# A change to a kernel

A Trainium2 kernel in raw Bass. Each change is traced through the code before it is run; then its result is given, and at the end why.

## The inputs

From the reference program:

~~~python
kernel_name = 'mk_xattn_ffn_d1_seqx_r8_c3c947'
~~~

The reference program's inputs, by name, type and shape:

~~~text
x: float32 [16, 128, 256]
ctx_2048: float32 [16, 128, 256]
L0_xattn_time_decay: float32 [256]
L0_xattn_time_first: float32 [256]
L0_ffn_W1: float32 [1024, 256]
L0_ffn_W2: float32 [256, 1024]
~~~

## The kernel

This version passes the check below. Lines that stand in the diff are not repeated here, as marked.

~~~python
from contextlib import ExitStack
import concourse.bass as bass
from concourse import mybir
P = 128
EPS = 1e-5
Q_SCALE = 0.1
Q_MAX = 32767.0
Q_MIN = -32768.0
ALU = mybir.AluOpType
ACT = mybir.ActivationFunctionType
F32 = mybir.dt.float32
I16 = mybir.dt.int16
U16 = mybir.dt.uint16
I32 = mybir.dt.int32
F16 = mybir.dt.float16
BF16 = mybir.dt.bfloat16
Z_SCALE = 2048.0
A_SCALE = 16.0
AX_X = mybir.AxisListType.X
def build_wkv_ffn(nc, x, ctx_v, time_decay, time_first, w1, w2, out):
    NB, T, C = x.shape
    F = w1.shape[0]
    CH = C // P
    FT = F // P
    SIZES = (2, 4, 4, 4, 2)
    G = len(SIZES)
    STARTS = [sum(SIZES[:g]) for g in range(G)]
# ... lines 28 to 38 stand in the diff
        return tile[:, 0:2 * SIZES[g] * T]
    def as_steps(view):
        return view.rearrange("p (a b t) -> p a b t", a=2, t=T)
    AT = dict(turn_y=0, turn_z=4, turn_second=1, turn_first=6,
# ... lines 43 to 55 stand in the diff
        def psum(name, shape):
            return ctx.enter_context(nc.psum_tensor(name, shape, F32))
        def sem(name):
            return ctx.enter_context(nc.semaphore(name))
        ident = sb("ident", [P, P])
        xs = sb("xs", [P, NB, C])
        ev_nat = sb("ev_nat", [P, NB, C])
        e_nat = sb("e_nat", [P, NB, C])
        w1_nat = sb("w1_nat", [P, FT, C])
        w2_nat = sb("w2_nat", [P, CH, F])
        w1T = sb("w1T", [P, CH, F])
        w2T = sb("w2T", [P, FT, C])
        w1Tb = sb("w1Tb", [P, CH, F], BF16)
        w2Tb = sb("w2Tb", [P, FT, C], BF16)
        low_bits = sb("low_bits", [P, 2])
        ones = sb("ones", [P, P])
        n_inexact = sb("n_inexact", [P, 1])
        inexact = sb("inexact", [1, 1], I32)
        out_scale = sb("out_scale", [P, 1])
        par = sb("par", [P, 2, CH])
        par_t = sb("par_t", [P, 3, CH])
        decay = sb("decay", [P, CH])
        em = sb("em", [P, CH])
        eu = sb("eu", [P, CH])
        keep = sb("keep", [P, 2 * GT])
        decay_row = sb("decay_row", [P, CH, 2 * GT])
        minus_half = sb("minus_half", [P, GB])
        st1 = sb("st1", [P, NB, 6])
        mv1 = sb("mv1", [P, NB, 2])
        ve1 = sb("ve1", [P, NB])
        rstd1 = sb("rstd1", [P, NB])
        nmr1 = sb("nmr1", [P, NB])
        st2 = sb("st2", [P, NB, 6])
        mv2 = sb("mv2", [P, NB, 2])
        ve2 = sb("ve2", [P, NB])
# ... lines 91 to 99 stand in the diff
        z = sb("z", [P, GB, C])
# ... lines 101 to 110 stand in the diff
        ps_h = psum("ps_h", [P, 2, GT])
        ps_o = psum("ps_o", [P, GB, C])
        x_in = [sem(f"x_in{g}") for g in range(G)]
        v_in = [sem(f"v_in{g}") for g in range(G)]
        par_in = sem("par_in")
        w1_in = sem("w1_in")
        w2_in = sem("w2_in")
        out_done = [sem(f"out_done{p}") for p in range(2)]
        consts_filled = sem("consts_filled")
        ident_ready = sem("ident_ready")
        keep_ready = sem("keep_ready")
        par_steps = sem("par_steps")
        signs_ready = sem("signs_ready")
        coeffs_ready = sem("coeffs_ready")
        decay_ready = sem("decay_ready")
        stats1 = sem("stats1")
        aggr1 = sem("aggr1")
        var1_ready = sem("var1_ready")
        rstd1_ready = sem("rstd1_ready")
        nmr1_ready = sem("nmr1_ready")
        e_ready = sem("e_ready")
        ev_ready = sem("ev_ready")
        wkv_turned = sem("wkv_turned")
        scanned = sem("scanned")
        ee_ready = sem("ee_ready")
# ... lines 136 to 141 stand in the diff
        x1_ready = sem("x1_ready")
        stats2 = sem("stats2")
        aggr2 = sem("aggr2")
        var2_ready = sem("var2_ready")
        rstd2_ready = sem("rstd2_ready")
        z_ready = sem("z_ready")
        z_turned = sem("z_turned")
        zT_ready = sem("zT_ready")
        w_turned = sem("w_turned")
        w_copied = sem("w_copied")
        w_rounded = sem("w_rounded")
        bits_ready = sem("bits_ready")
        bits_summed = sem("bits_summed")
        inexact_ready = sem("inexact_ready")
        zT_hi_ready = sem("zT_hi_ready")
        zT_lo_ready = sem("zT_lo_ready")
        hi_by_pool = sem("hi_by_pool")
# ... lines 159 to 169 stand in the diff
        ps_free = [ps_h[:, 0, :], ps_h[:, 1, :],
                   ps_o[:, 0:2, :].rearrange("p b c -> p (b c)"), ps_o[:, 2:4, :].rearrange("p b c -> p (b c)")]
        def weight_step(n):
            if n < 4:
                h, q = n // 2, n % 2
                src = [w1_nat[:, 4 * q + i, h * P:(h + 1) * P] for i in range(4)]
                return src, w1T[:, h, 4 * q * P:(4 * q + 4) * P]
            m = n - 4
            src = [w2_nat[:, d, (2 * m + i) * P:(2 * m + i + 1) * P] for i in range(2) for d in range(CH)]
            return src, w2T[:, 2 * m:2 * m + 2, :].rearrange("p f c -> p (f c)")
        block = ctx.enter_context(nc.Block())
        @block.sync
        def _(sp):
            for g in range(G):
                b = batches(g)
                sp.dma_start(xs[:, b, :], x[b].rearrange("b t c -> t b c")).then_inc(x_in[g], 16)
                if g == 0:
                    sp.dma_start(par[:, 0, :], time_decay.rearrange("(h p) -> p h", p=P),
                                 allow_slow_non_contiguous=True).then_inc(par_in, 16)
                    sp.dma_start(par[:, 1, :], time_first.rearrange("(h p) -> p h", p=P),
                                 allow_slow_non_contiguous=True).then_inc(par_in, 16)
                sp.dma_start(ev_nat[:, b, :], ctx_v[b].rearrange("b t c -> t b c")).then_inc(v_in[g], 16)
                if g == 1:
                    sp.dma_start(w1_nat[:], w1.rearrange("(f p) c -> p f c", p=P)).then_inc(w1_in, 16)
                    sp.dma_start(w2_nat[:], w2.rearrange("(d p) f -> p d f", p=P)).then_inc(w2_in, 16)
            for g in range(G):
                sp.wait_ge(sum_ready, g + 1)
                sp.dma_start(out[batches(g)].rearrange("b t c -> t b c"),
                             out_sb[:, g % 2, 0:SIZES[g]]).then_inc(out_done[g % 2], 16)
            for p in range(2):
                sp.wait_ge(out_done[p], 16 * len(range(p, G, 2)))
        @block.gpsimd
        def _(pool):
            PL.memset(ident[:], 0.0).then_inc(consts_filled, 1)
            PL.memset(minus_half[:], -0.5).then_inc(consts_filled, 1)
            PL.memset(keep[:], 1.0).then_inc(consts_filled, 1)
            PL.memset(ones[:], 1.0).then_inc(consts_filled, 1)
            pool.wait_ge(consts_filled, 4)
            PL.memset(keep[:].rearrange("p (n t) -> p n t", t=T)[:, :, 0:1], 0.0).then_inc(keep_ready, 1)
            PL.affine_select(out=ident[:], in_=ident[:], compare_op=ALU.not_equal, fill=1.0, base=0,
                             pattern=[[-1, P]], channel_multiplier=1).then_inc(ident_ready, 1)
            def root1(g):
                pool.wait_ge(var1_ready, g + 1)
                PL.tensor_tensor(rstd1[:, batches(g)], ve1[:, batches(g)], minus_half[:, 0:SIZES[g]],
                                 ALU.pow).then_inc(rstd1_ready, 1)
            def times_v(g):
                b = batches(g)
                pool.wait_ge(e_ready, g + 1)
                pool.wait_ge(v_in[g], 16)
                PL.tensor_tensor(ev_nat[:, b, :], e_nat[:, b, :], ev_nat[:, b, :], ALU.mult).then_inc(ev_ready, 1)
            def root2(g):
# ... lines 221 to 269 stand in the diff
                a.wait_ge(signs_ready, 3)
                S.activation(par_t[:, 0, :], par_t[:, 0, :], ACT.Exp).then_inc(par_steps, 1)
                a.wait_ge(par_steps, 1)
                S.activation(decay[:], par_t[:, 0, :], ACT.Exp, scale=-1.0).then_inc(coeffs_ready, 1)
                S.activation(em[:], par_t[:, 1, :], ACT.Exp, scale=-1.0).then_inc(coeffs_ready, 1)
                S.activation(eu[:], par_t[:, 2, :], ACT.Exp).then_inc(coeffs_ready, 1)
            def exp_k(g):
                a.wait_ge(nmr1_ready, g + 1)
                for b in range(STARTS[g], STARTS[g] + SIZES[g]):
                    last = S.activation(e_nat[:, b, :], xs[:, b, :], ACT.Exp,
                                        scale=rstd1[:, b:b + 1], bias=nmr1[:, b:b + 1])
                last.then_inc(e_ready, 1)
            def scaled_copy(g, h):
                a.wait_ge(scanned, CH * g + h + 1)
                if g == 0 and h == 0:
                    a.wait_ge(coeffs_ready, 3)
                if g >= 1:
                    a.wait_ge(numden_ready, CH * (g - 1) + h + 1)
                S.activation(pair(ee[h], g), pair(wkv_banks(g, h), g), ACT.Copy,
# ... lines 289 to 299 stand in the diff
            def copy_z(g):
                a.wait_ge(z_turned, g + 1)
                if g >= 2:
                    a.wait_ge(h_ready, FT * (g - 1))
                S.activation(pair(zT[g % 2], g), pair(ps_yz, g), ACT.Copy,
# ... lines 305 to 353 stand in the diff
                        if f == AT["scale_second"]:
                            scaled_copy(g + 2, 1)
                        if f == AT["guess"]:
                            S.preload_act_table_set("natural_log_exp_and_others")
# ... lines 358 to 364 stand in the diff
                v.wait_ge(source_ready, source_count)
                for b in range(STARTS[g], STARTS[g] + SIZES[g]):
                    last = V.bn_stats(st[:, b, :], xs[:, b, :])
                last.then_inc(stats, 1)
                v.wait_ge(stats, g + 1)
                for b in range(STARTS[g], STARTS[g] + SIZES[g]):
                    last = V.bn_aggr(mv[:, b, :], st[:, b, :])
                last.then_inc(aggr, 1)
                v.wait_ge(aggr, g + 1)
                V.tensor_scalar(ve[:, batches(g)], mv[:, batches(g), 1], EPS, None,
                                ALU.add).then_inc(var_ready, 1)
            def statistics1(g):
                statistics(g, x_in[g], 16, st1, mv1, ve1, stats1, aggr1, var1_ready)
            def statistics2(g):
                statistics(g, x1_ready, g + 1, st2, mv2, ve2, stats2, aggr2, var2_ready)
            def shift1(g):
                b = batches(g)
                v.wait_ge(rstd1_ready, g + 1)
                V.scalar_tensor_tensor(out=nmr1[:, b], in0=mv1[:, b, 0], scalar=-1.0, in1=rstd1[:, b],
                                       op0=ALU.mult, op1=ALU.mult).then_inc(nmr1_ready, 1)
            def signs():
                v.wait_ge(par_in, 32)
                V.tensor_scalar(par_t[:, 0, :], par[:, 0, :], 30.0, None, ALU.min).then_inc(signs_ready, 1)
                V.tensor_scalar(par_t[:, 1, :], par[:, 1, :], 0.0, None, ALU.max).then_inc(signs_ready, 1)
                V.tensor_scalar(par_t[:, 2, :], par[:, 1, :], 0.0, None, ALU.min).then_inc(signs_ready, 1)
            def decay_rows():
                v.wait_ge(keep_ready, 1)
                v.wait_ge(coeffs_ready, 3)
                for h in range(CH):
# ... lines 394 to 405 stand in the diff
                v.wait_ge(inexact_ready, 1)
                V.tensor_copy(inexact[:], n_inexact[0:1, :]).then_inc(inexact_ready, 1)
                V.tensor_scalar(out_scale[:], n_inexact[:], 0.0, 1.0 - 1.0 / A_SCALE,
                                ALU.is_gt, ALU.mult).then_inc(inexact_ready, 1)
                v.wait_ge(inexact_ready, 3)
                V.tensor_scalar(out_scale[:], out_scale[:], 1.0 / A_SCALE, None,
                                ALU.add).then_inc(inexact_ready, 1)
                v.wait_ge(inexact_ready, 4)
            def scan(g, h):
                v.wait_ge(wkv_turned, CH * g + h + 1)
                V.tensor_tensor_scan(pair(state[h], g), pair(decay_row[:, h, :], g),
                                     pair(wkv_banks(g, h), g), 0.0,
                                     ALU.mult, ALU.add).then_inc(scanned, 1)
# ... lines 419 to 448 stand in the diff
                V.tensor_tensor(own, own, pair(ps_yz, g), ALU.subtract).then_inc(x1_ready, 1)
            def normalise2(g):
                v.wait_ge(rstd2_ready, g + 1)
                if g >= 1:
                    v.wait_ge(z_turned, g)
                for i in range(SIZES[g]):
                    b = STARTS[g] + i
                    last = V.tensor_scalar(z[:, i, :], xs[:, b, :], mv2[:, b, 0:1], rstd2[:, b:b + 1],
                                           ALU.subtract, ALU.mult)
                last.then_inc(z_ready, 1)
            def z_low(g):
                v.wait_ge(zT_hi_ready, g + 1)
                if g >= 2:
# ... lines 462 to 492 stand in the diff
                if g >= 2:
                    v.wait_ge(out_done[g % 2], 16 * (g // 2))
                V.scalar_tensor_tensor(out=out_sb[:, g % 2, 0:SIZES[g]].rearrange("p b c -> p (b c)"),
                                       in0=ps_o[:, 0:SIZES[g]].rearrange("p b c -> p (b c)"),
                                       scalar=out_scale[:],
                                       in1=xs[:, batches(g), :].rearrange("p b c -> p (b c)"),
                                       op0=ALU.mult, op1=ALU.add).then_inc(sum_ready, 1)
            signs()
            statistics1(0)
            shift1(0)
            statistics1(1)
            decay_rows()
            shift1(1)
            scan(0, 0)
            scan(0, 1)
            combine(0, 0)
            combine(0, 1)
            statistics1(2)
            shift1(2)
            scan(1, 0)
            newton_step(0)
            divide(0)
            statistics1(3)
            shift1(3)
            combine(1, 0)
            add_attention(0)
            statistics2(0)
            scan(1, 1)
            statistics1(4)
# ... lines 522 to 528 stand in the diff
            divide(1)
# ... lines 530 to 542 stand in the diff
                        if f == AT["add_attention"]:
                            add_attention(g + 1)
                            statistics2(g + 1)
                        if f == AT["normalise"]:
                            normalise2(g + 1)
                        if f == AT["z_low"]:
                            z_low(g + 1)
                    if g + 2 < G:
                        if f == AT["combine_first"]:
                            combine(g + 2, 0)
                        if f == AT["scan_second"]:
                            scan(g + 2, 1)
                        if f == AT["combine_second"]:
                            combine(g + 2, 1)
                        if f == AT["newton"]:
                            newton_step(g + 2)
                        if f == AT["divide"]:
# ... lines 560 to 569 stand in the diff
            def turn_wkv(g, h):
                u = CH * g + h
                if u >= 2:
                    pe.wait_ge(scanned, u if u > 2 else 1)
                    pe.wait_ge(ee_ready, u if u > 2 else 1)
                pe.wait_ge(ev_ready, g + 1)
                to = as_steps(pair(wkv_banks(g, h), g))
                for a, src in enumerate((ev_nat, e_nat)):
                    for i in range(SIZES[g]):
                        last = PE.transpose(to[:, a, i, :], src[:, STARTS[g] + i, h * P:(h + 1) * P],
                                            ident[:])
                last.then_inc(wkv_turned, 1)
            def turn_weights(n):
                if n == 0:
                    pe.wait_ge(w1_in, 16)
                if n == 4:
                    pe.wait_ge(w2_in, 16)
                if n >= 4:
                    pe.wait_ge(w_copied, n - 3)
                for i, src in enumerate(weight_step(n)[0]):
                    last = PE.transpose(ps_free[n % 4][:, i * P:(i + 1) * P], src, ident[:])
                last.then_inc(w_turned, 1)
            def turn_y(g):
                pe.wait_ge(y_ready, g + 1)
                if g >= 1:
                    pe.wait_ge(zT_ready, g)
                y = as_steps(pair(y_neg, g))
                for i in range(SIZES[g]):
                    for h in range(CH):
                        to = i * C + h * P
                        last = PE.transpose(ps_yz[:, to:to + P], y[:, h, i, :], ident[:])
                last.then_inc(y_turned, 1)
            def turn_z(g):
                pe.wait_ge(x1_ready, g + 1)
                pe.wait_ge(z_ready, g + 1)
                to = as_steps(pair(ps_yz, g))
                for h in range(CH):
                    for i in range(SIZES[g]):
                        last = PE.transpose(to[:, h, i, :], z[:, i, h * P:(h + 1) * P], ident[:])
                last.then_inc(z_turned, 1)
            def ask_weights():
                pe.wait_ge(w_copied, 8)
                pe.wait_ge(bits_ready, 2)
                PE.matmul(ps_free[0][:, 0:2], ones[:], low_bits[:], start=True,
                          stop=True).then_inc(bits_summed, 1)
                pe.wait_ge(w_rounded, 2)
                pe.wait_ge(inexact_ready, 2)
                return pe.value_load(inexact[0:1, 0:1])
            def hidden(g, f, split):
                n = FT * g + f
# ... lines 620 to 629 stand in the diff
                    gt = SIZES[g] * T
                    last = PE.matmul(ps_h[:, n % 2, 0:gt], weights[:, h, f * P:(f + 1) * P],
                                     part[g % 2][:, h * gt:(h + 1) * gt],
                                     start=(k == 0), stop=(k == len(products) - 1))
                last.then_inc(h_ready, 1)
            def project(g, f, split):
# ... lines 636 to 646 stand in the diff
                last.then_inc(act_used, 1)
            def feed_forward(split):
                for g in range(G):
                    for f in range(FT):
                        hidden(g, f, split)
                        if g + 1 < G:
                            if f == AT["turn_y"]:
                                turn_y(g + 1)
                            if f == AT["turn_z"]:
                                turn_z(g + 1)
                        if g + 2 < G and f == AT["turn_second"]:
                            turn_wkv(g + 2, 1)
                        if g + 3 < G and f == AT["turn_first"]:
                            turn_wkv(g + 3, 0)
                        if n_of(g, f) >= LAG:
                            project(*before(g, f, LAG), split)
                for f in range(FT - LAG, FT):
                    project(G - 1, f, split)
# ... lines 665 to 679 stand in the diff
            with pe.If(changed):
                feed_forward(split=False)
            with pe.Else():
                feed_forward(split=True)
_INS = ["x", "ctx_2048", "L0_xattn_time_decay", "L0_xattn_time_first", "L0_ffn_W1", "L0_ffn_W2"]
def kernel(**inputs):
    import numpy as _np
    import concourse.bacc as _bacc
    from concourse import mybir as _mybir
    from concourse.bass_utils import run_bass_kernel_spmd as _run
    nc = _bacc.Bacc("TRN2", target_bir_lowering=False, num_devices=1)
    arrays, args = {}, []
    for name in _INS:
        a = _np.ascontiguousarray(inputs[name])
        arrays[f"in_{name}"] = a
        args.append(nc.dram_tensor(f"in_{name}", a.shape, _mybir.dt.from_np(a.dtype), kind="ExternalInput").ap())
    shape = arrays["in_x"].shape
    args.append(nc.dram_tensor("out_dram", shape, _mybir.dt.float32, kind="ExternalOutput").ap())
    build_wkv_ffn(nc, *args)
    r = _run(nc, [arrays], core_ids=[0])
    return r.results[0]["out_dram"]
~~~

## The check

Each version is built for the chip and then run in the instruction-level simulator with its race detector on. The run must end, and the outputs must be finite and agree with the reference within bounds. A version can fail by a data race, a semaphore race, a deadlock, NaN or inf, wrong values, a read of memory that it has not written, or a refusal by the build. The simulator fills memory that was never written with NaN and refuses most reads of bytes that still belong to an earlier tile.

## Change 1, to the kernel above

~~~diff
--- before.py
+++ after.py
@@ -28,11 +28,14 @@
     GB = max(SIZES)
     GT = GB * T
     assert T == P and GT == 512 and CH == 2 and w2.shape == (C, F) and sum(SIZES) == NB
-    A_BUF = 7
-    Q_BUF = 4
+    A_BUF = 4
+    Q_BUF = 3
+    PAIRS = FT // 2
+    GELU_LAG = 1
+    HIGH_LAG = 2
+    LOW_LAG = 3
     LAG = 5
-    POOL_HIGH = (0, 1, 2, 3, 4, 5, 6, 7)
-    ACT_QUANT = (0, 1, 2, 3, 4, 5, 6, 7)
+    POOL_HIGH = (0, 1, 2, 3)
     def batches(g):
         return slice(STARTS[g], STARTS[g] + SIZES[g])
     def pair(tile, g):
@@ -43,13 +46,17 @@
               add_attention=1, normalise=3, z_low=7, combine_first=2, scan_second=2, combine_second=4,
               newton=6, divide=7, scan_first=7,
               scale_first=0, scale_second=3, guess=5, copy_z=5,
-              root=2, z_high=6)
+              root=2, product=6, z_high=6)
     def n_of(g, f):
         return FT * g + f
     def before(g, f, k):
         return (FT * g + f - k) // FT, (FT * g + f - k) % FT
-    def done_by(owned, n):
-        return sum(m % FT in owned for m in range(n + 1))
+    def pair_at(g, f, lag):
+        n = FT * g + f - lag
+        return (n // FT, n % FT // 2) if 0 <= n < FT * G and n % 2 else None
+    def done_by(owned, m):
+        return sum(i % PAIRS in owned for i in range(m + 1))
+    TAIL = max(GELU_LAG, HIGH_LAG, LOW_LAG) + 1
     with ExitStack() as ctx:
         def sb(name, shape, dt=F32):
             return ctx.enter_context(nc.sbuf_tensor(name, shape, dt))
@@ -91,9 +98,7 @@
         rstd2 = sb("rstd2", [P, NB])
         state = [sb(f"state{h}", [P, 2 * GT]) for h in range(CH)]
         ee = [sb(f"ee{h}", [P, 2 * GT]) for h in range(CH)]
-        num = sb("num", [P, CH * GT])
-        den = sb("den", [P, CH * GT])
-        log_den = sb("log_den", [P, CH * GT])
+        numden = sb("numden", [P, CH, 2 * GT])
         rden = sb("rden", [P, CH * GT])
         newton = sb("newton", [P, CH * GT])
         y_neg = sb("y_neg", [P, CH * GT])
@@ -101,10 +106,10 @@
         zT = [sb(f"zT{p}", [P, CH * GT]) for p in range(2)]
         zT_hi = [sb(f"zT_hi{p}", [P, CH * GT], F16) for p in range(2)]
         zT_lo = [sb(f"zT_lo{p}", [P, CH * GT], F16) for p in range(2)]
-        hq = sb("hq", [P, Q_BUF, GT], I16)
-        act = sb("act", [P, A_BUF, GT])
-        act_hi = sb("act_hi", [P, A_BUF, GT], F16)
-        act_lo = sb("act_lo", [P, A_BUF, GT], F16)
+        hq = sb("hq", [P, Q_BUF, 2 * GT], I16)
+        act = sb("act", [P, A_BUF, 2 * GT])
+        act_hi = sb("act_hi", [P, A_BUF, 2 * GT], F16)
+        act_lo = sb("act_lo", [P, A_BUF, 2 * GT], F16)
         out_sb = sb("out_sb", [P, 2, GB, C])
         ps_wkv = psum("ps_wkv", [P, 2 * GT])
         ps_yz = psum("ps_yz", [P, 2 * GT])
@@ -136,6 +141,7 @@
         numden_ready = sem("numden_ready")
         log_ready = sem("log_ready")
         rden_ready = sem("rden_ready")
+        product_ready = sem("product_ready")
         newton_ready = sem("newton_ready")
         y_ready = sem("y_ready")
         y_turned = sem("y_turned")
@@ -159,11 +165,16 @@
         hi_by_dve = sem("hi_by_dve")
         act_lo_ready = sem("act_lo_ready")
         h_ready = sem("h_ready")
-        hq_by_dve = sem("hq_by_dve")
-        hq_by_act = sem("hq_by_act")
+        hq_ready = sem("hq_ready")
         act_ready = sem("act_ready")
         act_used = sem("act_used")
         sum_ready = sem("sum_ready")
+        def halves(tile, g):
+            return pair(tile, g).rearrange("p (h n) -> p h n", h=CH)
+        def nums(g):
+            return numden[:, :, 0:SIZES[g] * T]
+        def dens(g):
+            return numden[:, :, SIZES[g] * T:2 * SIZES[g] * T]
         def wkv_banks(g, h):
             return ps_yz if (g, h) == (0, 1) else ps_wkv
         V, S, PL, PE = nc.vector, nc.scalar, nc.gpsimd, nc.tensor
@@ -221,49 +232,60 @@
                 pool.wait_ge(var2_ready, g + 1)
                 PL.tensor_tensor(rstd2[:, batches(g)], ve2[:, batches(g)], minus_half[:, 0:SIZES[g]],
                                  ALU.pow).then_inc(rstd2_ready, 1)
-            def round_weights():
-                pool.wait_ge(w_copied, 4)
-                PL.tensor_scalar(w1Tb[:], w1T[:], 1.0, 1.0, ALU.mult, ALU.mult).then_inc(w_rounded, 1)
-                pool.wait_ge(w_copied, 8)
-                PL.tensor_scalar(w2Tb[:], w2T[:], 1.0, 1.0, ALU.mult, ALU.mult).then_inc(w_rounded, 1)
+            def round_weights(k):
+                full, rounded = ((w1T, w1Tb), (w2T, w2Tb))[k]
+                pool.wait_ge(w_copied, 4 * (k + 1))
+                PL.tensor_scalar(rounded[:], full[:], 1.0, 1.0, ALU.mult, ALU.mult).then_inc(w_rounded, 1)
             def z_high(g):
                 pool.wait_ge(zT_ready, g + 1)
                 if g >= 2:
                     pool.wait_ge(h_ready, FT * (g - 1))
                 PL.tensor_scalar(pair(zT_hi[g % 2], g), pair(zT[g % 2], g), 1.0, 1.0,
                                  ALU.mult, ALU.mult).then_inc(zT_hi_ready, 1)
-            def high_part(g, f):
-                n = FT * g + f
-                pool.wait_ge(act_ready, n + 1)
-                if n >= A_BUF:
-                    pool.wait_ge(act_used, n - A_BUF + 1)
-                t = slice(0, SIZES[g] * T)
-                PL.tensor_scalar(act_hi[:, n % A_BUF, t], act[:, n % A_BUF, t], A_SCALE, 1.0,
+            def high_part(g, k):
+                m = PAIRS * g + k
+                pool.wait_ge(act_ready, m + 1)
+                if m >= A_BUF:
+                    pool.wait_ge(act_used, 2 * (m - A_BUF + 1))
+                PL.tensor_scalar(pair(act_hi[:, m % A_BUF], g), pair(act[:, m % A_BUF], g), A_SCALE, 1.0,
                                  ALU.mult, ALU.mult).then_inc(hi_by_pool, 1)
+            def newton_product(g):
+                pool.wait_ge(rden_ready, g + 1)
+                if g >= 1:
+                    pool.wait_ge(y_ready, g)
+                PL.tensor_tensor(halves(newton, g), dens(g), halves(rden, g), ALU.mult).then_inc(product_ready, 1)
             root1(0)
             times_v(0)
             root1(1)
             times_v(1)
             root1(2)
+            newton_product(0)
             root1(3)
             times_v(2)
             root2(0)
             root1(4)
+            newton_product(1)
             z_high(0)
-            round_weights()
+            round_weights(0)
+            round_weights(1)
             times_v(3)
             for g in range(G):
                 for f in range(FT):
                     if f == AT["root"] and g + 1 < G:
                         root2(g + 1)
-                    if n_of(g, f) >= 1 and (f - 1) % FT in POOL_HIGH:
-                        high_part(*before(g, f, 1))
+                    at = pair_at(g, f, HIGH_LAG)
+                    if at and at[1] in POOL_HIGH:
+                        high_part(*at)
+                    if f == AT["product"] and g + 2 < G:
+                        newton_product(g + 2)
                     if f == AT["z_high"] and g + 1 < G:
                         z_high(g + 1)
                     if f == 6 and g == 0:
                         times_v(4)
-            if FT - 1 in POOL_HIGH:
-                high_part(G - 1, FT - 1)
+            for f in range(FT, FT + TAIL):
+                at = pair_at(G - 1, f, HIGH_LAG)
+                if at and at[1] in POOL_HIGH:
+                    high_part(*at)
         @block.scalar
         def _(a):
             def coefficients():
@@ -289,11 +311,11 @@
                              scale=eu[:, h:h + 1]).then_inc(ee_ready, 1)
             def reciprocal_guess(g):
                 a.wait_ge(numden_ready, CH * (g + 1))
-                S.activation(pair(log_den, g), pair(den, g), ACT.Ln).then_inc(log_ready, 1)
+                if g >= 1:
+                    a.wait_ge(newton_ready, g)
+                S.activation(halves(rden, g), dens(g), ACT.Ln).then_inc(log_ready, 1)
                 a.wait_ge(log_ready, g + 1)
-                if g >= 1:
-                    a.wait_ge(newton_ready, 2 * g)
-                S.activation(pair(rden, g), pair(log_den, g), ACT.Exp, scale=-1.0).then_inc(rden_ready, 1)
+                S.activation(pair(rden, g), pair(rden, g), ACT.Exp, scale=-1.0).then_inc(rden_ready, 1)
             def weights(n):
                 a.wait_ge(w_turned, n + 1)
                 S.activation(weight_step(n)[1], ps_free[n % 4], ACT.Copy).then_inc(w_copied, 1)
@@ -305,49 +327,48 @@
                              scale=Z_SCALE).then_inc(zT_ready, 1)
             def quantise(g, f):
                 n = FT * g + f
+                m = n // 2
                 a.wait_ge(h_ready, n + 1)
-                if n >= Q_BUF:
-                    a.wait_ge(act_ready, n - Q_BUF + 1)
-                t = slice(0, SIZES[g] * T)
-                S.activation(hq[:, n % Q_BUF, t], ps_h[:, n % 2, t], ACT.Identity,
-                             scale=1.0 / (Q_SCALE * Z_SCALE)).then_inc(hq_by_act, 1)
-            def gelu(g, f):
-                n = FT * g + f
-                if f in ACT_QUANT:
-                    a.wait_ge(hq_by_act, done_by(ACT_QUANT, n))
-                else:
-                    a.wait_ge(hq_by_dve, n + 1 - done_by(ACT_QUANT, n))
-                if n >= A_BUF:
-                    a.wait_ge(act_used, n - A_BUF + 1)
-                t = slice(0, SIZES[g] * T)
-                S.activation(act[:, n % A_BUF, t], hq[:, n % Q_BUF, t], ACT.Gelu_apprx_tanh,
-                             scale=Q_SCALE).then_inc(act_ready, 1)
+                if m >= Q_BUF and n % 2 == 0:
+                    a.wait_ge(act_ready, m - Q_BUF + 1)
+                gt = SIZES[g] * T
+                S.activation(hq[:, m % Q_BUF, n % 2 * gt:(n % 2 + 1) * gt], ps_h[:, n % 2, 0:gt],
+                             ACT.Identity, scale=1.0 / (Q_SCALE * Z_SCALE)).then_inc(hq_ready, 1)
+            def gelu(g, k):
+                m = PAIRS * g + k
+                a.wait_ge(hq_ready, 2 * (m + 1))
+                if m >= A_BUF:
+                    a.wait_ge(act_used, 2 * (m - A_BUF + 1))
+                S.activation(pair(act[:, m % A_BUF], g), pair(hq[:, m % Q_BUF], g),
+                             ACT.Gelu_apprx_tanh, scale=Q_SCALE).then_inc(act_ready, 1)
             S.preload_act_table_set("natural_log_exp_and_others")
             coefficients()
             exp_k(0)
             exp_k(1)
             scaled_copy(0, 0)
             scaled_copy(0, 1)
-            for n in range(2):
-                weights(n)
+            weights(0)
+            weights(1)
             reciprocal_guess(0)
             exp_k(2)
             scaled_copy(1, 0)
-            for n in range(2, 5):
-                weights(n)
+            weights(2)
+            weights(3)
+            weights(4)
             exp_k(3)
-            for n in range(5, 8):
-                weights(n)
+            weights(5)
+            weights(6)
+            weights(7)
             copy_z(0)
             scaled_copy(1, 1)
             reciprocal_guess(1)
             exp_k(4)
             for g in range(G):
                 for f in range(FT):
-                    if n_of(g, f) >= 1:
-                        gelu(*before(g, f, 1))
-                    if f in ACT_QUANT:
-                        quantise(g, f)
+                    at = pair_at(g, f, GELU_LAG)
+                    if at:
+                        gelu(*at)
+                    quantise(g, f)
                     if g + 2 < G:
                         if f == AT["scale_first"]:
                             scaled_copy(g + 2, 0)
@@ -358,7 +379,10 @@
                             reciprocal_guess(g + 2)
                     if g + 1 < G and f == AT["copy_z"]:
                         copy_z(g + 1)
-            gelu(G - 1, FT - 1)
+            for f in range(FT, FT + TAIL):
+                at = pair_at(G - 1, f, GELU_LAG)
+                if at:
+                    gelu(*at)
         @block.vector
         def _(v):
             def statistics(g, source_ready, source_count, st, mv, ve, stats, aggr, var_ready):
@@ -394,12 +418,11 @@
                     V.tensor_scalar(decay_row[:, h, :], keep[:], decay[:, h:h + 1], None,
                                     ALU.mult).then_inc(decay_ready, 1)
                 v.wait_ge(decay_ready, 2)
-            def look_at_weights():
-                for k, (w, arrived) in enumerate(((w1_nat, w1_in), (w2_nat, w2_in))):
-                    v.wait_ge(arrived, 16)
-                    halves = w[:].rearrange("p a b -> p (a b)").bitcast(U16).rearrange("p (n e) -> p n e", e=2)
-                    V.tensor_reduce(low_bits[:, k:k + 1], halves[:, :, 0], AX_X,
-                                    ALU.max).then_inc(bits_ready, 1)
+            def look_at_weights(k):
+                w, arrived = ((w1_nat, w1_in), (w2_nat, w2_in))[k]
+                v.wait_ge(arrived, 16)
+                halves = w[:].rearrange("p a b -> p (a b)").bitcast(U16).rearrange("p (n e) -> p n e", e=2)
+                V.tensor_reduce(low_bits[:, k:k + 1], halves[:, :, 0], AX_X, ALU.max).then_inc(bits_ready, 1)
             def judge_weights():
                 v.wait_ge(bits_summed, 1)
                 V.tensor_reduce(n_inexact[:], ps_free[0][:, 0:2], AX_X, ALU.add).then_inc(inexact_ready, 1)
@@ -419,30 +442,23 @@
             def combine(g, h):
                 v.wait_ge(scanned, CH * g + h + 1)
                 v.wait_ge(ee_ready, CH * g + h + 1)
-                past, own = as_steps(pair(state[h], g)), as_steps(pair(ee[h], g))
-                for a, t in enumerate((num, den)):
-                    to = as_steps(pair(t, g))[:, h]
-                    V.scalar_tensor_tensor(out=to[:, :, 1:T], in0=past[:, a, :, 0:T - 1],
-                                           scalar=em[:, h:h + 1], in1=own[:, a, :, 1:T],
-                                           op0=ALU.mult, op1=ALU.add)
-                    last = V.scalar_tensor_tensor(out=to[:, :, 0], in0=past[:, a, :, 0],
-                                                  scalar=em[:, h:h + 1], in1=own[:, a, :, 0],
-                                                  op0=ALU.mult, op1=ALU.add)
-                last.then_inc(numden_ready, 1)
+                past, own = pair(state[h], g), pair(ee[h], g)
+                to = pair(numden[:, h], g)
+                past, own, to = (x.rearrange("p (n t) -> p n t", t=T) for x in (past, own, to))
+                V.scalar_tensor_tensor(out=to[:, :, 1:T], in0=past[:, :, 0:T - 1], scalar=em[:, h:h + 1],
+                                       in1=own[:, :, 1:T], op0=ALU.mult, op1=ALU.add)
+                V.scalar_tensor_tensor(out=to[:, :, 0], in0=past[:, :, 0], scalar=em[:, h:h + 1],
+                                       in1=own[:, :, 0], op0=ALU.mult, op1=ALU.add).then_inc(numden_ready, 1)
             def newton_step(g):
-                v.wait_ge(rden_ready, g + 1)
-                V.tensor_tensor(pair(newton, g), pair(den, g), pair(rden, g),
-                                ALU.mult).then_inc(newton_ready, 1)
-                v.wait_ge(newton_ready, 2 * g + 1)
+                v.wait_ge(product_ready, g + 1)
                 V.scalar_tensor_tensor(out=pair(newton, g), in0=pair(newton, g), scalar=2.0,
                                        in1=pair(rden, g), op0=ALU.subtract,
                                        op1=ALU.mult).then_inc(newton_ready, 1)
             def divide(g):
-                v.wait_ge(newton_ready, 2 * g + 2)
+                v.wait_ge(newton_ready, g + 1)
                 if g >= 1:
                     v.wait_ge(y_turned, g)
-                V.tensor_tensor(pair(y_neg, g), pair(num, g), pair(newton, g),
-                                ALU.mult).then_inc(y_ready, 1)
+                V.tensor_tensor(halves(y_neg, g), nums(g), halves(newton, g), ALU.mult).then_inc(y_ready, 1)
             def add_attention(g):
                 own = xs[:, batches(g), :].rearrange("p b c -> p (b c)")
                 v.wait_ge(y_turned, g + 1)
@@ -462,31 +478,21 @@
                     v.wait_ge(h_ready, FT * (g - 1))
                 V.tensor_tensor(pair(zT_lo[g % 2], g), pair(zT[g % 2], g), pair(zT_hi[g % 2], g),
                                 ALU.subtract).then_inc(zT_lo_ready, 1)
-            def quantise(g, f):
-                n = FT * g + f
-                v.wait_ge(h_ready, n + 1)
-                if n >= Q_BUF:
-                    v.wait_ge(act_ready, n - Q_BUF + 1)
-                t = slice(0, SIZES[g] * T)
-                V.tensor_scalar(hq[:, n % Q_BUF, t], ps_h[:, n % 2, t], 1.0 / (Q_SCALE * Z_SCALE), None,
-                                ALU.mult).then_inc(hq_by_dve, 1)
-            def high_part(g, f):
-                n = FT * g + f
-                v.wait_ge(act_ready, n + 1)
-                if n >= A_BUF:
-                    v.wait_ge(act_used, n - A_BUF + 1)
-                t = slice(0, SIZES[g] * T)
-                V.tensor_scalar(act_hi[:, n % A_BUF, t], act[:, n % A_BUF, t], A_SCALE, None,
+            def high_part(g, k):
+                m = PAIRS * g + k
+                v.wait_ge(act_ready, m + 1)
+                if m >= A_BUF:
+                    v.wait_ge(act_used, 2 * (m - A_BUF + 1))
+                V.tensor_scalar(pair(act_hi[:, m % A_BUF], g), pair(act[:, m % A_BUF], g), A_SCALE, None,
                                 ALU.mult).then_inc(hi_by_dve, 1)
-            def low_part(g, f):
-                n = FT * g + f
-                if f in POOL_HIGH:
-                    v.wait_ge(hi_by_pool, done_by(POOL_HIGH, n))
+            def low_part(g, k):
+                m = PAIRS * g + k
+                if k in POOL_HIGH:
+                    v.wait_ge(hi_by_pool, done_by(POOL_HIGH, m))
                 else:
-                    v.wait_ge(hi_by_dve, n + 1 - done_by(POOL_HIGH, n))
-                t = slice(0, SIZES[g] * T)
-                V.scalar_tensor_tensor(out=act_lo[:, n % A_BUF, t], in0=act[:, n % A_BUF, t],
-                                       scalar=A_SCALE, in1=act_hi[:, n % A_BUF, t], op0=ALU.mult,
+                    v.wait_ge(hi_by_dve, m + 1 - done_by(POOL_HIGH, m))
+                V.scalar_tensor_tensor(out=pair(act_lo[:, m % A_BUF], g), in0=pair(act[:, m % A_BUF], g),
+                                       scalar=A_SCALE, in1=pair(act_hi[:, m % A_BUF], g), op0=ALU.mult,
                                        op1=ALU.subtract).then_inc(act_lo_ready, 1)
             def add_ffn(g):
                 v.wait_ge(act_used, FT * (g + 1))
@@ -522,7 +528,8 @@
             shift1(4)
             normalise2(0)
             combine(1, 1)
-            look_at_weights()
+            look_at_weights(0)
+            look_at_weights(1)
             z_low(0)
             judge_weights()
             newton_step(1)
@@ -530,13 +537,11 @@
             scan(2, 0)
             for g in range(G):
                 for f in range(FT):
-                    if n_of(g, f) >= 2:
-                        gb, fb = before(g, f, 2)
-                        if fb not in POOL_HIGH:
-                            high_part(gb, fb)
-                        low_part(gb, fb)
-                    if f not in ACT_QUANT:
-                        quantise(g, f)
+                    at = pair_at(g, f, LOW_LAG)
+                    if at:
+                        if at[1] not in POOL_HIGH:
+                            high_part(*at)
+                        low_part(*at)
                     if f == LAG and g >= 1:
                         add_ffn(g - 1)
                     if g + 1 < G:
@@ -560,10 +565,12 @@
                             divide(g + 2)
                     if g + 3 < G and f == AT["scan_first"]:
                         scan(g + 3, 0)
-            for f in (FT - 2, FT - 1):
-                if f not in POOL_HIGH:
-                    high_part(G - 1, f)
-                low_part(G - 1, f)
+            for f in range(FT, FT + TAIL):
+                at = pair_at(G - 1, f, LOW_LAG)
+                if at:
+                    if at[1] not in POOL_HIGH:
+                        high_part(*at)
+                    low_part(*at)
             add_ffn(G - 1)
         @block.tensor
         def _(pe):
@@ -620,10 +627,7 @@
                 if f == 0:
                     pe.wait_ge(zT_lo_ready, g + 1)
                 if n >= 2:
-                    if (n - 2) % FT in ACT_QUANT:
-                        pe.wait_ge(hq_by_act, done_by(ACT_QUANT, n - 2))
-                    else:
-                        pe.wait_ge(hq_by_dve, n - 1 - done_by(ACT_QUANT, n - 2))
+                    pe.wait_ge(hq_ready, n - 1)
                 weights, parts = (w1Tb, (zT_hi, zT_lo)) if split else (w1T, (zT,))
                 products = [(h, part) for h in range(CH) for part in parts]
                 for k, (h, part) in enumerate(products):
@@ -636,11 +640,13 @@
                 n = FT * g + f
                 if f == 0 and g >= 1:
                     pe.wait_ge(sum_ready, g)
-                pe.wait_ge(act_lo_ready, n + 1)
+                m, gt = n // 2, SIZES[g] * T
+                pe.wait_ge(act_lo_ready, m + 1)
                 weights, parts = (w2Tb, (act_hi, act_lo)) if split else (w2T, (act,))
                 for i in range(SIZES[g]):
                     for part in parts:
-                        last = PE.matmul(ps_o[:, i, :], part[:, n % A_BUF, i * T:(i + 1) * T],
+                        last = PE.matmul(ps_o[:, i, :],
+                                         part[:, m % A_BUF, n % 2 * gt + i * T:n % 2 * gt + (i + 1) * T],
                                          weights[:, f, :],
                                          start=(f == 0 and i % 2 == 0 and part is parts[0]),
                                          stop=(f == FT - 1), skip_group_check=True)
@@ -665,15 +671,17 @@
             pe.wait_ge(ident_ready, 1)
             turn_wkv(0, 0)
             turn_wkv(0, 1)
-            for n in range(2):
-                turn_weights(n)
+            turn_weights(0)
+            turn_weights(1)
             turn_wkv(1, 0)
-            for n in range(2, 4):
-                turn_weights(n)
+            turn_weights(2)
+            turn_weights(3)
             turn_y(0)
             turn_wkv(1, 1)
-            for n in range(4, 8):
-                turn_weights(n)
+            turn_weights(4)
+            turn_weights(5)
+            turn_weights(6)
+            turn_weights(7)
             turn_z(0)
             turn_wkv(2, 0)
             changed = ask_weights()
~~~

### Trace

1. The diff, in order.
   - Constants: `A_BUF` 7→4, `Q_BUF` 4→3, in slots now twice as wide; `PAIRS`, three lags, `POOL_HIGH` over pairs, `pair_at`, `TAIL`.
   - SBUF: `num`, `den`, `log_den` become `numden`; `hq`, `act`, `act_hi`, `act_lo` are widened.
   - Semaphores: `product_ready` added; `hq_by_dve` and `hq_by_act` merged into `hq_ready`. Views `halves`, `nums`, `dens` added.
   - Pool: `round_weights(k)`, pairwise `high_part`, new `newton_product`.
   - ACT: Ln into `rden`, all quantising, pairwise `gelu`.
   - DVE: merged `combine`, shorter `newton_step`, strided `divide`, pairwise `low_part`; its `quantise` is gone.
   - PE: `hidden` waits on `hq_ready`; `project` indexes half a slot. Prologue loops are unrolled.

2. Space. The asserts and `weight_step` give T=128, C=256, NB=16, FT=8.
   - `xs`, `ev_nat`, `e_nat`: 49152. Weights, four fp32 and two bf16: 40960. `ident`, `ones`: 1024. `keep`, `decay_row`: 12288.
   - `state`, `ee`: 16384. `numden`: 8192. `rden`, `newton`, `y_neg`: 12288. `z`: 4096. `zT` and its two fp16 parts: 16384.
   - `hq`: 6144. `act`: 16384. `act_hi`, `act_lo`: 16384. `out_sb`: 8192.
   - These make 207872 bytes, and the small tiles about 1450: roughly 209320 per partition. The Trainium skill's SBUF page gives about 208 KiB usable, 212992. About 3.6 KiB remain, enough for some padding of the twenty or so small tiles. The change itself adds 2048 bytes.

3. Does the merged `combine` keep the layout? `pair(state[h], g)` holds numerator steps, then denominator steps, each gt=SIZES[g]*T wide. Viewed as `(n t)` with t=128, n is 4 or 8, so the one-step shift stays inside each batch and column 0 is written by the second op. `nums` takes 0:gt and `dens` gt:2gt of each h. `halves(rden, g)` splits 2gt into h blocks of gt, the order that the old `as_steps(pair(t, g))[:, h]` wrote. Every element is written before a read, and the shapes [P,2,gt] match.

4. Can `combine(g, h)` overwrite `numden` while ACT or Pool still reads group g-1? DVE issues `newton_step(0)` and `divide(0)` before `combine(1, 0)`. `newton_step(0)` waits `product_ready` 1; Pool's product waits `rden_ready` 1; that Exp follows Ln through `log_ready`. Both foreign readers are therefore finished. `divide(0)`, which reads `nums`, precedes on DVE, and `statistics1(3)` between the two waits on `stats1` for an increment that DVE issues after `divide(0)`, which covers it. Later groups combine at f=2 and 4 after newton at 6 and divide at 7 of the previous trip; `combine(2, 0)` follows `divide(1)`; each time `add_attention` at f=1 has waited `y_turned`, which follows that divide's `y_ready`. Ordered.

5. Is `rden` safe as Ln's destination? Ln(g) waits `newton_ready` ≥ g, now one increment per group, so `newton_step(g-1)`, the last reader, is done; Pool's read came before that step. The in-place Exp waits `log_ready` g+1. For `newton`, `newton_product(g)` waits `y_ready` ≥ g, hence `divide(g-1)` has read it. DVE's in-place step waits `product_ready`, and `divide` waits `newton_ready` g+1. The Pool op has SBUF operands only, which suits an engine without PSUM access. The arithmetic remains (den·r − 2)·r.

6. Does the Pool prologue deadlock? `newton_product(0)` stands before `root1(3)`. It needs `reciprocal_guess(0)`, which needs `combine(0, 1)` and weights 0 and 1; those need `root1(0)`, `root1(1)` and `times_v(0)`, all earlier. DVE reaches `newton_step(0)` through `shift1(2)`, served by the earlier `root1(2)`, and `scan(1, 0)`, served by `times_v(1)`. `newton_product(1)` stands after `root1(4)`, and needs `combine(1, 1)`, then `scaled_copy(1, 1)`, `copy_z(0)`, `turn_z(0)` and `normalise2(0)`. That last uses `root2(0)`, already issued, and `shift1(4)` uses `root1(4)`, already issued. `exp_k(3)` on ACT uses `root1(3)`, also past. `z_high(0)` follows the product, while DVE's `z_low(0)` comes after `combine(1, 1)`. No cycle.

7. Do the pair indices cover everything? For gelu, n=2 gives pair 0, n=4 pair 1. Last group: f=8 gives 39, pair 3 of group 4; f=9 gives 40 and None. High: f=9 gives 39. Low: f=8 gives 37, f=10 gives 39. TAIL is 4, so f runs 8 to 11 and nothing is dropped or repeated. FT is even, so no pair crosses groups. `POOL_HIGH` covers all four pairs, `done_by` is m+1, and DVE's `high_part` is not issued.

8. Slot reuse. `hq`: n=6, m=3 waits `act_ready` 1, so pair 0 has left slot 0; n=7 follows on the same FIFO engine. `gelu` m=4 waits `act_used` 2: both projections of pair 0, each of which followed `act_lo_ready` 1, hence Pool's and DVE's reads too. `high_part` has its own `act_used` wait, and `low_part` inherits it through `hi_by_pool`. `ps_h`: `hidden` n waits `hq_ready` n-1, which is quantise n-2 complete. `project` n=5 reads slot 2 at gt+i*T, where quantise and gelu put odd steps. Exact throughout.

9. Can four act slots starve the pipeline? `gelu` m runs at ACT step 2m+2 and needs projection 2m-7, issued at PE step 2m-2. That projection needs low of pair m-4 at DVE step 2m-4, high at Pool step 2m-5, gelu at ACT step 2m-6. For an even projection at PE step s, its pair ends at s-4: gelu at s-3, high at s-2, low at s-1. Every link points backwards.

10. The loop's side work: scale_second at ACT 3, combine at DVE 4, guess at ACT 5, product at Pool 6, newton at DVE 6, divide at 7. Pool has no `high_part` at even f, and DVE's low at 6 needs Pool step 5. `copy_z` at ACT 5 follows `turn_z` at PE 4; `z_high` at Pool 6 follows it, `z_low` at DVE 7. `add_ffn` at DVE 5 needs PE step 4's projection, whose low part was at DVE 2. PE's step 5 then gets `sum_ready`. No forward dependency appears.

11. The semaphores each have one incrementing engine where changed: `hq_ready` ACT, `product_ready` Pool, `newton_ready` DVE. No ambiguous wait arises. Riskiest is Pool's new read of `dens` against the next `combine`; `v.wait_ge(product_ready, g + 1)` closes it. SBUF headroom is the remaining small doubt. A pass is forecast.

Verdict before the run: it passes the check (chance of passing: 87 in 100).

### Result

The version passed the check.

## Why change 1 passed

A near version deadlocked:

~~~text
DeadlockException: Deadlock detected!
simulate(): machine quiescent with 35 timeline(s) still parked — deadlock:
  core 0 I-102: parked on SemWait { wait: SyncWait { sync_type: semaphore, id: 124, ant_name: Some("var1_ready"), wait_mode: sem_ge_imm, wait_value: Some(4), wait_reg: None }, receive_overhead_ns: 35 }
  core 0 I-254: parked on SemWait { wait: SyncWait { sync_type: semaphore, id: 147, ant_name: Some("w_turned"), wait_mode: sem_ge_imm, wait_value: Some(5), wait_reg: None }, receive_overhead_ns: 8 }
[cut]
~~~

From that version to this one:

~~~diff
--- before.py
+++ after.py
@@ -260,7 +260,7 @@
             times_v(1)
             root1(2)
+            newton_product(0)
             root1(3)
             times_v(2)
-            newton_product(0)
             root2(0)
             root1(4)
~~~

The most fragile place is where `newton_product(0)` sits in Pool's prologue. DVE issues `newton_step(0)` and `divide(0)` before `statistics1(3)`, and `newton_step(0)` begins with `v.wait_ge(product_ready, g + 1)`. Pool's `root1(3)` begins with `pool.wait_ge(var1_ready, g + 1)`, that is 4, a value only `statistics1(3)` produces.

The near version placed `newton_product(0)` after `root1(3)` and `times_v(2)`. Pool then waited for a variance behind DVE's Newton step, and that step waited for a product behind Pool's own wait. The message fits: `var1_ready` parked at `wait_value: Some(4)` is likely `root1(3)`.

The other printed wait is a consequence. `w_turned` at 5 is likely ACT's `weights(4)`: PE issues `turn_weights(4)` after `turn_y(0)`, which waits on `y_ready` from `divide(0)`.

In this version `newton_product(0)` precedes `root1(3)`. Its `rden_ready` needs from Pool only the constants, `root1(0)`, `times_v(0)` and `root1(1)`, all issued earlier, so the product runs, DVE reaches `statistics1(3)`, and `root1(3)` is released.

The deciding rule comes from the code, with the message as evidence: each engine works through its stream in order, so a producer must not stand behind a wait that needs its own result. The chip was not run.

The trace in hindsight. The forecast was right. Step 6 decided it: it places `newton_product(0)` before `root1(3)` and shows that the product's needs are served by earlier Pool work. It does not state the reverse edge, that `root1(3)` itself depends on the product through `newton_step(0)` and `statistics1(3)`; the near run supplies it.

Step 11 picks the `dens` read as riskiest, whereas the near run shows the prologue order to be the tight spot.

Recounted, the large tiles make 207872 bytes and the small ones 1444. The result settles the open doubt about SBUF headroom. No step rested on left-out lines.

To carry over. When part of a chain moves to another engine's in-order stream, check each wait placed ahead of the new producer there: follow it to the engine that satisfies it and see whether that engine first waits for the new result.
